# Residual output path of the second layer: early store of x, accumulating DMA for the attention result, smaller x pool, and small step-order edits

A Trainium2 kernel in Tile, reviewed for correctness before it was run.

## The reference

~~~python
import numpy as np
import jax
import jax.numpy as jnp
def _softmax(x, axis=-1):
    return jax.nn.softmax(x, axis=axis)
def _gelu(x):
    return jax.nn.gelu(x, approximate=True)
def _silu(x):
    return jax.nn.silu(x)
def _sigmoid(x):
    return jax.nn.sigmoid(x)
def _layernorm(x, axis=-1, eps=1e-5):
    m = jnp.mean(x, axis=axis, keepdims=True)
    v = jnp.var(x, axis=axis, keepdims=True)
    return (x - m) / jnp.sqrt(v + eps)
def _scatter_add(tgt, idx, src, axis=0):
    return tgt.at[idx].add(src)
def _segment_sum(src, seg, n):
    return jax.ops.segment_sum(src, seg, n)
kernel_name = 'mk_adj_preln_d2_adj_512_15693a'
def setup_inputs(seed: int = 0):
    np.random.seed(seed)
    _w = jnp.asarray
    def _rec_inputs():
        import jax
        import jax.numpy as jnp
        _gk = jax.random.key(seed)
        x = 7.22e-05 + 1 * jax.random.normal(jax.random.fold_in(_gk, 1), (128, 128, 512), jnp.float32)
        _w = (1.0 + jnp.arange(128, dtype=jnp.float32)) ** -0.5
        _w = _w / _w.mean()
        _pij = jnp.clip(0.125 * _w[:, None] * _w[None, :], 0.0, 1.0)
        _a = jax.random.uniform(jax.random.fold_in(_gk, 2), (128, 128)) < _pij
        _af = _a.astype(jnp.float32)
        adj = _af
        return x, adj
    x, adj = _rec_inputs()
    def _L0_gnn_setup():
        import jax, jax.numpy as jnp
        import numpy as np
        B, N, D = (8, 2048, 512)
        key = jax.random.key(seed)
        k1, k2, k3, k4, k5 = jax.random.split(key, 5)
        neuron_states = jax.random.normal(k1, (B, N, D), dtype=jnp.float32)
        adjacency = jax.random.randint(k2, (N, N), 0, 2).astype(jnp.float32)
        scale = 1.0 / np.sqrt(D)
        Wq = jax.random.normal(k3, (D, D), dtype=jnp.float32) * scale
        Wk = jax.random.normal(k4, (D, D), dtype=jnp.float32) * scale
        Wv = jax.random.normal(k5, (D, D), dtype=jnp.float32) * scale
        return {'neuron_states': neuron_states, 'adjacency': adjacency, 'Wq': Wq, 'Wk': Wk, 'Wv': Wv}
    _L0_gnn_all = _L0_gnn_setup()
    _L0_gnn_in = {k: v for k, v in _L0_gnn_all.items() if k in ('Wq', 'Wk', 'Wv', )}
    del _L0_gnn_all
    def _L1_gnn_setup():
        import jax, jax.numpy as jnp
        import numpy as np
        B, N, D = (4, 2048, 512)
        H, HD = (8, 64)
        key = jax.random.key(seed)
        ks = jax.random.split(key, 6)
        x = jax.random.normal(ks[0], (B, N, D), dtype=jnp.float32)
        adj = (jax.random.uniform(ks[1], (N, N)) < 0.1).astype(jnp.float32)
        adj = jnp.maximum(adj, jnp.eye(N, dtype=jnp.float32))
        s = 0.02
        Wq = jax.random.normal(ks[2], (D, H * HD), dtype=jnp.float32) * s
        Wk = jax.random.normal(ks[3], (D, H * HD), dtype=jnp.float32) * s
        Wv = jax.random.normal(ks[4], (D, H * HD), dtype=jnp.float32) * s
        bq = jnp.zeros((H * HD,), dtype=jnp.float32)
        bk = jnp.zeros((H * HD,), dtype=jnp.float32)
        bv = jnp.zeros((H * HD,), dtype=jnp.float32)
        return {'x': x, 'adj': adj, 'Wq': Wq, 'bq': bq, 'Wk': Wk, 'bk': bk, 'Wv': Wv, 'bv': bv}
    _L1_gnn_all = _L1_gnn_setup()
    _L1_gnn_in = {k: v for k, v in _L1_gnn_all.items() if k in ('Wq', 'bq', 'Wk', 'bk', 'Wv', 'bv', )}
    del _L1_gnn_all
    return {
        "x": x,
        "adj": adj,
        "L0_gnn_Wq": _L0_gnn_in["Wq"],
        "L0_gnn_Wk": _L0_gnn_in["Wk"],
        "L0_gnn_Wv": _L0_gnn_in["Wv"],
        "L1_gnn_Wq": _L1_gnn_in["Wq"],
        "L1_gnn_bq": _L1_gnn_in["bq"],
        "L1_gnn_Wk": _L1_gnn_in["Wk"],
        "L1_gnn_bk": _L1_gnn_in["bk"],
        "L1_gnn_Wv": _L1_gnn_in["Wv"],
        "L1_gnn_bv": _L1_gnn_in["bv"],
    }
def reference(x, adj, L0_gnn_Wq, L0_gnn_Wk, L0_gnn_Wv, L1_gnn_Wq, L1_gnn_bq, L1_gnn_Wk, L1_gnn_bk, L1_gnn_Wv, L1_gnn_bv):
    import jax
    import jax.numpy as jnp
    def _L0_gnn_ref(neuron_states, adjacency, Wq, Wk, Wv):
        import jax, jax.numpy as jnp
        import numpy as np
        B, N, D = (8, 2048, 512)
        q = jnp.einsum('bnd,ed->bne', neuron_states, Wq)
        k = jnp.einsum('bnd,ed->bne', neuron_states, Wk)
        v = jnp.einsum('bnd,ed->bne', neuron_states, Wv)
        rel = jnp.einsum('bnd,bmd->bnm', q, k)
        rel = adjacency.T[None, :, :] * rel
        rel = rel / jnp.linalg.norm(rel, axis=2, keepdims=True)
        return jnp.einsum('bnm,bmd->bnd', rel, v)
    def _L1_gnn_ref(x, adj, Wq, bq, Wk, bk, Wv, bv):
        import jax, jax.numpy as jnp
        import numpy as np
        B, N, D = (4, 2048, 512)
        H, HD = (8, 64)
        b, n, _ = x.shape
        q = (x @ Wq + bq).reshape(b, n, H, HD)
        k = (x @ Wk + bk).reshape(b, n, H, HD)
        v = (x @ Wv + bv).reshape(b, n, H, HD)
        scores = jnp.einsum('bihd,bjhd->bhij', q, k) / jnp.sqrt(jnp.float32(HD))
        mask = jnp.where(adj == 0, jnp.float32(-1000000000.0), jnp.float32(0.0))
        scores = scores + mask[None, None, :, :]
        weights = jax.nn.softmax(scores, axis=-1)
        out = jnp.einsum('bhij,bjhd->bihd', weights, v)
        return out.reshape(b, n, H * HD)
    h = jnp.maximum(_layernorm(x, axis=-1), 0.0)
    x = x + _L0_gnn_ref(h, adj, L0_gnn_Wq, L0_gnn_Wk, L0_gnn_Wv)
    h = jnp.maximum(_layernorm(x, axis=-1), 0.0)
    x = x + _L1_gnn_ref(h, adj, L1_gnn_Wq, L1_gnn_bq, L1_gnn_Wk, L1_gnn_bk, L1_gnn_Wv, L1_gnn_bv)
    return x
_drawn_inputs = setup_inputs
def setup_inputs(seed=0):
    import zlib
    import numpy as np
    out = dict(_drawn_inputs(seed))
    spreads = {'L1_gnn_bq': (0.0, 0.8), 'L1_gnn_bk': (0.0, 0.8), 'L1_gnn_bv': (0.0, 0.1)}
    factors = {'L1_gnn_Wq': 8.0, 'L1_gnn_Wk': 8.0}
    for name, (base, spread) in spreads.items():
        noise = np.random.default_rng([zlib.crc32(name.encode()), seed]).standard_normal(out[name].shape)
        drawn = base * np.exp(spread * noise) if base else spread * noise
        out[name] = jnp.asarray(drawn.astype(out[name].dtype))
    for name, factor in factors.items():
        out[name] = (out[name] * factor).astype(out[name].dtype)
    return out
~~~

## The kernel before

This version passed the check below.

~~~python
from contextlib import ExitStack
import concourse.bass as bass
import concourse.tile as tile
from concourse import mybir
from concourse.bass import ts
from concourse.masks import make_identity
from concourse._compat import with_exitstack
F32 = mybir.dt.float32
AF = mybir.ActivationFunctionType
ALU = mybir.AluOpType
AX = mybir.AxisListType
P = 128
G = 4
EPS = 1e-5
NEG = -1.0e9
@with_exitstack
def kernel_body(
    ctx: ExitStack,
    tc: tile.TileContext,
    x: bass.AP,
    adj: bass.AP,
    wq0: bass.AP,
    wk0: bass.AP,
    wv0: bass.AP,
    wq1: bass.AP,
    bq1: bass.AP,
    wk1: bass.AP,
    bk1: bass.AP,
    wv1: bass.AP,
    bv1: bass.AP,
    out: bass.AP,
):
    nc = tc.nc
    B, N, D = x.shape
    assert N == P and B % G == 0
    KD = D // P
    H, HD = 8, 64
    NH = KD
    NG = B // G
    HF = D // 2
    PSUM = bass.MemoryType.PSUM
    const = ctx.enter_context(tc.tile_pool(name="const", bufs=1))
    xpool = ctx.enter_context(tc.tile_pool(name="xpool", bufs=12))
    hpool = ctx.enter_context(tc.tile_pool(name="hpool", bufs=1))
    ppool = ctx.enter_context(tc.tile_pool(name="ppool", bufs=1))
    rpool = ctx.enter_context(tc.tile_pool(name="rpool", bufs=4))
    npool = ctx.enter_context(tc.tile_pool(name="npool", bufs=3))
    tpool = ctx.enter_context(tc.tile_pool(name="tpool", bufs=2))
    wpool = ctx.enter_context(tc.tile_pool(name="wpool", bufs=3))
    work = ctx.enter_context(tc.tile_pool(name="work", bufs=2))
    small = ctx.enter_context(tc.tile_pool(name="small", bufs=8))
    scratch = ctx.enter_context(
        tc.tile_pool(name="scratch", bufs=4, space=bass.MemoryType.DRAM)
    )
    ps_mm = ctx.enter_context(tc.tile_pool(name="ps_mm", bufs=4, space=PSUM))
    ps_s = ctx.enter_context(tc.tile_pool(name="ps_s", bufs=1, space=PSUM))
    ps_o = ctx.enter_context(tc.tile_pool(name="ps_o", bufs=2, space=PSUM))
    x_tiles = {}
    def load(g: int, b: int, queue):
        xb = xpool.tile([P, D], F32, tag="xb", name=f"xb_{g}_{b}")
        queue.dma_start(xb, x[g * G + b])
        x_tiles[g, b] = xb
    ident = const.tile([P, P], F32, tag="ident", name="ident")
    make_identity(nc, ident)
    ones = const.tile([P, 32], F32, tag="ones", name="ones")
    nc.vector.memset(ones, 1.0)
    mhalf = const.tile([P, G], F32, tag="mhalf", name="mhalf")
    nc.vector.memset(mhalf, -0.5)
    W11, W21, W22, T1, T2, T3, T4N = range(7)
    wc = {
        n: const.tile([P, 7, 2, HF], F32, tag=f"wc_{n}", name=f"wc_{n}") for n in ("a", "v0", "q", "k", "v1")
    }
    def sums(n: str, w12, eng):
        c = wc[n]
        eng.tensor_tensor(c[:, T1], w12, c[:, W11], ALU.subtract)
        eng.tensor_tensor(c[:, T2], c[:, W22], c[:, T1], ALU.subtract)
        eng.tensor_tensor(c[:, T3], c[:, W22], w12, ALU.subtract)
        eng.tensor_tensor(c[:, T4N], c[:, W21], c[:, T2], ALU.subtract)
    raw = {}
    for name, w, tag in (("q", wq0, "pq"), ("k", wk0, "pk"), ("v", wv0, "pv0")):
        raw[name] = ppool.tile([P, KD, D], F32, tag=tag, name=f"raw_{name}")
    for k in range(KD):
        for name, w, queue in (("q", wq0, nc.scalar), ("k", wk0, nc.sync)):
            queue.dma_start(raw[name][:, k, :], w[ts(k, P), :])
    for b in range(G):
        load(0, b, nc.sync)
    adj_sb = const.tile([P, P], F32, tag="adj", name="adj_sb")
    nc.sync.dma_start(adj_sb, adj)
    nc.sync.dma_start(raw["v"], wv0.rearrange("(k p) d -> p k d", p=P))
    mask = const.tile([P, P], F32, tag="mask", name="mask")
    bq_sb = const.tile([P, NH], F32, tag="bq", name="bq_sb")
    bk_sb = const.tile([P, NH], F32, tag="bk", name="bk_sb")
    bv_sb = const.tile([P, H * HD], F32, tag="bv", name="bv_sb")
    w12 = {}
    def place(n: str, m: int, ps, w12, copy):
        copy(wc[n][:, W11 if m < 2 else W21, m % 2, :], ps[:, 0:HF])
        copy(w12[:, m, :] if m < 2 else wc[n][:, W22, m % 2, :], ps[:, HF:D])
    def weights0(between):
        a12 = rpool.tile([P, 2, HF], F32, tag="r", name="a12")
        idle = ps_o.tile([P, P], F32, tag="po", name="idle")
        for _ in range(16):
            nc.tensor.transpose(idle, ident, ident)
        pa = [ps_mm.tile([P, D], F32, tag="mm", name=f"pa_{m}") for m in range(KD)]
        for k in range(KD):
            for m in range(KD):
                nc.tensor.matmul(
                    pa[m], lhsT=raw["q"][:, k, ts(m, P)], rhs=raw["k"][:, k, :],
                    start=(k == 0), stop=(k == KD - 1),
                )
            if k == KD - 2:
                between()
        for m in range(KD):
            place("a", m, pa[m], a12, nc.vector.tensor_copy)
        sums("a", a12, nc.vector)
    def weights_v0():
        v12 = rpool.tile([P, 2, HF], F32, tag="r", name="v12")
        for m in range(KD):
            pt = ps_mm.tile([P, KD, P], F32, tag="mm", name=f"pwv_{m}")
            for k in range(KD):
                nc.tensor.transpose(pt[:, k, :], raw["v"][:, k, ts(m, P)], ident)
            place("v0", m, pt.rearrange("p k e -> p (k e)"), v12, nc.scalar.copy)
        w12["v0"] = v12
        nc.vector.tensor_scalar(mask, adj_sb, 0.0, NEG, ALU.is_equal, ALU.mult)
    def load1():
        for name, w in (("q", wq1), ("k", wk1), ("v1", wv1)):
            wr = w.rearrange("(k p) d -> p k d", p=P)
            nc.gpsimd.dma_start(
                wc[name][:, W11 : W21 + 1].rearrange("p h k d -> p (h k) d"), wr[:, :, 0:HF]
            )
            nc.gpsimd.dma_start(wc[name][:, W22], wr[:, 2:4, HF:D])
            w12[name] = wpool.tile([P, 2, HF], F32, tag="wT", name=f"w12_{name}")
            nc.gpsimd.dma_start(w12[name], wr[:, 0:2, HF:D])
        nc.gpsimd.dma_start(bq_sb, bq1.rearrange("(e p) -> p e", p=P))
        nc.gpsimd.dma_start(bk_sb, bk1.rearrange("(e p) -> p e", p=P))
        nc.gpsimd.dma_start(bv_sb, bv1.partition_broadcast(P))
    class Weights1:
        def scale(self):
            SC = HD**-0.5
            nc.scalar.mul(wc["q"][:, 0:3], wc["q"][:, 0:3], SC)
            nc.scalar.mul(w12["q"], w12["q"], SC)
            nc.scalar.mul(bq_sb, bq_sb, SC)
        def sumw(self):
            sums("v0", w12["v0"], nc.gpsimd)
        def loadx(self):
            for b in range(G):
                load(2, b, nc.gpsimd)
        def sumq(self):
            sums("q", w12["q"], nc.vector)
        def sumk(self):
            sums("k", w12["k"], nc.vector)
        def sumv(self):
            sums("v1", w12["v1"], nc.gpsimd)
    EN = mybir.EngineType
    TB, BK = 4, 32
    def send_blocks(src, n: int, name: str):
        f = 8 * BK // n
        d = scratch.tile([n, P, TB, f], F32, tag=f"d{n}", name=f"d_{name}")
        nc.scalar.dma_start(d.rearrange("n p j f -> p n (j f)"), src.rearrange("p n j f -> p n (j f)"))
        return d
    def fetch_blocks(d, n: int, name: str):
        u = tpool.tile([P, n * TB, 8 * BK // n], F32, tag="u", name=f"u_{name}")
        dv = d.rearrange("n (i q) j f -> j q (n i) f", q=BK)
        for j in range(TB):
            nc.sync.dma_start(u[j * BK : (j + 1) * BK], dv[j])
        return u
    class Product:
        def __init__(self, layer, n: str, dest, turned: bool, bias=None, name: str = ""):
            self.h, self.c, self.dest, self.turned = layer, wc[n], dest, turned
            self.bias, self.name, self.ps, self.r = bias, name, {}, {}
        def quarter(self, i, j):
            if self.turned:
                return self.dest[:, 2 * j : 2 * j + 2, i * HF : (i + 1) * HF]
            return self.dest[:, 2 * i : 2 * i + 2, j * HF : (j + 1) * HF]
        def mm(self, bank: str, w: int, xs, first: bool):
            if first:
                self.ps[bank] = ps_mm.tile([P, 2, HF], F32, tag="mm", name=f"{self.name}_{bank}")
            ps = self.ps[bank]
            for m in range(2):
                for k in range(2):
                    ws, xk = self.c[:, w, k, :], xs[:, k, :]
                    lhsT, rhs = (ws[:, ts(m, P)], xk) if self.turned else (xk[:, ts(m, P)], ws)
                    nc.tensor.matmul(
                        ps[:, m, :], lhsT=lhsT, rhs=rhs,
                        start=first and m == 0 and k == 0, stop=k == 1, skip_group_check=True,
                    )
            return ps
        def copy(self, to, ps, j):
            if self.bias is None:
                nc.scalar.copy(to, ps)
            elif self.turned:
                for m in range(2):
                    nc.scalar.activation(
                        to[:, m, :], ps[:, m, :], AF.Identity,
                        bias=self.bias[:, 2 * j + m : 2 * j + m + 1],
                    )
            else:
                row = self.bias[:, j * HF : (j + 1) * HF]
                nc.vector.tensor_tensor(to, ps, row[:, None, :].to_broadcast([P, 2, HF]), ALU.add)
        def keep(self, key: str, ps, j):
            self.r[key] = rpool.tile([P, 2, HF], F32, tag="r", name=f"{self.name}_{key}")
            self.copy(self.r[key], ps, j)
        def add(self, i, j, ps, key: str):
            nc.vector.tensor_tensor(self.quarter(i, j), ps, self.r.pop(key), ALU.add)
        def P1(self):
            self.keep("r1", self.mm("x", W11, self.h.x11, True), 0)
        def P2(self):
            self.add(0, 0, self.mm("y", W21, self.h.x12, True), "r1")
        def P5(self):
            self.keep("r5", self.mm("z", T1, self.h.s[0], True), 1)
        def P6(self):
            self.keep("r2", self.mm("x", T2, self.h.s[1], False), 1)
        def P3(self):
            self.add(0, 1, self.mm("z", W22, self.h.s[3], False), "r2")
        def P7(self):
            self.add(1, 1, self.mm("x", T3, self.h.s[2], False), "r5")
        def P4(self):
            self.copy(self.quarter(1, 0), self.mm("x", T4N, self.h.x22, False), 0)
    class Layer:
        n: int
        def __init__(self, g: int):
            n, self.g = self.n, g
            self.mv = small.tile([P, G, 2], F32, tag=f"mv{n}", bufs=2, name=f"mv{n}_{g}")
            self.rstd = small.tile([P, G], F32, tag=f"rstd{n}", bufs=2, name=f"rstd{n}_{g}")
            self.shift = small.tile([P, G], F32, tag=f"shift{n}", bufs=2, name=f"shift{n}_{g}")
            self.half, self.d, self.u = {}, {}, {}
        def load(self, b):
            if (self.g, b) not in x_tiles:
                load(self.g, b, nc.gpsimd)
        def stat(self, b):
            n, g = self.n, self.g
            st = small.tile([P, 6], F32, tag=f"st{n}", name=f"st{n}_{g}_{b}")
            nc.vector.bn_stats(st, x_tiles[g, b])
            nc.vector.bn_aggr(self.mv[:, b, :], st)
        def inv(self, i):
            two = slice(2 * i, 2 * i + 2)
            mean, rstd, shift = self.mv[:, two, 0], self.rstd[:, two], self.shift[:, two]
            nc.gpsimd.tensor_scalar(rstd, self.mv[:, two, 1], EPS, None, ALU.add)
            nc.gpsimd.tensor_tensor(rstd, rstd, mhalf[:, 0:2], ALU.pow)
            nc.gpsimd.tensor_scalar(shift, mean, -1.0, None, ALU.mult)
            nc.gpsimd.tensor_tensor(shift, shift, rstd, ALU.mult)
        def hn(self, i):
            n, g = self.n, self.g
            hn = npool.tile([P, 2, TB, KD, BK], F32, tag="e", name=f"hn{n}_{g}_{i}")
            for r in range(2):
                b = 2 * i + r
                nc.scalar.activation(
                    hn[:, r], x_tiles[g, b].rearrange("p (k j q) -> p j k q", j=TB, q=BK), AF.Relu,
                    bias=self.shift[:, b : b + 1], scale=self.rstd[:, b : b + 1],
                )
            self.d[i] = send_blocks(hn.rearrange("p n j k q -> p n j (k q)"), 2, f"h{n}_{g}_{i}")
        def rd(self, i):
            self.u[i] = fetch_blocks(self.d.pop(i), 2, f"h{self.n}_{self.g}_{i}")
        def T(self, i):
            half = self.half_tile(i)
            nc.vector.transpose(
                half.rearrange("p k (t i) -> p t k i", i=BK),
                self.u.pop(i).rearrange("p t (k q) -> p t k q", q=BK),
            )
        def hn_pe(self, i):
            hn = npool.tile([P, 2, KD, P], F32, tag="e", name=f"hn_{i}")
            for r in range(2):
                b = 2 * i + r
                nc.scalar.activation(
                    hn[:, r].rearrange("p k q -> p (k q)"), x_tiles[self.g, b], AF.Relu,
                    bias=self.shift[:, b : b + 1], scale=self.rstd[:, b : b + 1],
                )
            self.d[i] = hn
        def turn_pe(self, i):
            half, hn = self.half_tile(i), self.d.pop(i)
            for r in range(2):
                pt = ps_o.tile([P, KD, P], F32, tag="po", name=f"pt_{2 * i + r}")
                for k in range(KD):
                    nc.tensor.transpose(pt[:, k, :], hn[:, r, k, :], ident)
                nc.scalar.copy(half[:, :, ts(r, P)], pt)
        def half_tile(self, i):
            n, g = self.n, self.g
            half = hpool.tile([P, KD, HF], F32, tag=f"h{n}{i}", name=f"h{n}_{g}_{i}")
            self.half[i] = half
            if i == 0:
                self.x11, self.x12 = half[:, 0:2, :], half[:, 2:4, :]
            else:
                self.x21, self.x22 = half[:, 0:2, :], half[:, 2:4, :]
            return half
        def sumA(self):
            n, g = self.n, self.g
            self.s = {
                i: hpool.tile([P, 2, HF], F32, tag=f"s{n}{i}", name=f"s{n}_{g}_{i}")
                for i in ((0, 1, 2, 3) if n == 0 else (0, 1, 3))
            }
            if n:
                self.s[2] = self.x21
            nc.vector.tensor_tensor(self.s[0], self.x21, self.x22, ALU.add)
            nc.vector.tensor_tensor(self.s[1], self.s[0], self.x11, ALU.subtract)
        def sumB(self):
            nc.vector.tensor_tensor(self.s[3], self.x12, self.s[1], ALU.subtract)
            nc.vector.tensor_tensor(self.s[2], self.x11, self.x21, ALU.subtract)
        def turned(self, k, b):
            return self.half[b // 2][:, k, ts(b % 2, P)]
    class Layer0(Layer):
        n = 0
        def start(self):
            g = self.g
            self.gT = ppool.tile([P, KD, G * P], F32, tag="pgv", name=f"gT_{g}")
            self.v = ppool.tile([P, G, D], F32, tag="pv0", name=f"v0_{g}")
            self.po = {}
            self.G = Product(self, "a", self.gT, True, name=f"pg_{g}")
            self.V = Product(self, "v0", self.v, False, name=f"pv0_{g}")
        def R(self):
            pr = ps_o.tile([P, G, P], F32, tag="po", name=f"pr_{self.g}")
            for b in range(G):
                for k in range(KD):
                    nc.tensor.matmul(
                        pr[:, b, :], lhsT=self.turned(k, b), rhs=self.gT[:, k, ts(b, P)],
                        start=(k == 0), stop=(k == KD - 1),
                    )
            self.pr = pr
        def mask_rel(self):
            pr = self.pr
            self.rel = work.tile([P, G, P], F32, tag="rel", bufs=1, name=f"rel_{self.g}")
            nc.vector.tensor_tensor(
                self.rel, pr, adj_sb[:, None, :].to_broadcast([P, G, P]), ALU.mult
            )
        def square(self):
            self.sq = rpool.tile([P, G, P], F32, tag="r", name=f"sq_{self.g}")
            nc.scalar.activation(
                self.sq.rearrange("p c (b q) -> p b c q", q=BK),
                self.rel.rearrange("p b (c q) -> p b c q", q=BK),
                AF.Square,
            )
        def N(self):
            pn = self.V.ps["y"].rearrange("p m (b q) -> p (m b) q", q=BK)[:, 0:G, :]
            for c in range(TB):
                nc.tensor.matmul(
                    pn[c * BK : (c + 1) * BK, :, :], lhsT=ones, rhs=self.sq[:, c, :],
                    start=True, stop=True, skip_group_check=True,
                )
        def norms(self):
            self.rn = small.tile([P, G], F32, tag="rn", name=f"rn_{self.g}")
            sums = small.tile([P, G, BK], F32, tag="sums", bufs=1, name=f"sums_{self.g}")
            nc.vector.transpose(sums.rearrange("p b q -> p (b q)"), self.V.ps["y"].rearrange("p m h -> p (m h)")[:, 0:P])
            nc.gpsimd.tensor_tensor(self.rn, sums[:, :, 0], mhalf, ALU.pow)
        def O(self, b):
            po = ps_o.tile([P, D], F32, tag="po", name=f"po0_{self.g}_{b}")
            nc.tensor.matmul(po, lhsT=self.rel[:, b, :], rhs=self.v[:, b, :], start=True, stop=True)
            self.po[b] = po
        def xO(self, b):
            po = self.po.pop(b)
            xb = x_tiles[self.g, b]
            nc.vector.scalar_tensor_tensor(xb, po, self.rn[:, b : b + 1], xb, ALU.mult, ALU.add)
    class Layer1(Layer):
        n = 1
        def start(self):
            g = self.g
            self.qT = ppool.tile([P, NH, G * P], F32, tag="pq", name=f"qT_{g}")
            self.kT = ppool.tile([P, NH, G * P], F32, tag="pk", name=f"kT_{g}")
            self.Q = Product(self, "q", self.qT, True, bq_sb, name=f"pq_{g}")
            self.K = Product(self, "k", self.kT, True, bk_sb, name=f"pk_{g}")
            self.rs, self.wT, self.ps, self.nmax, self.po, self.e = {}, {}, {}, {}, {}, {}
            self.half_s = {}
            self.dw, self.uw, self.total, self.do, self.uo = {}, {}, {}, {}, {}
        def start_v(self):
            self.v = ppool.tile([P, G, D], F32, tag="pgv", name=f"v1_{self.g}")
            self.V = Product(self, "v1", self.v, False, bv_sb, name=f"pv1_{self.g}")
        def S(self, b):
            g = self.g
            if b == 1 or (b == 3 and g == NG - 1):
                half = [ps_o.tile([P, NH, P], F32, tag="po", name=f"pso_{g}_{r}") for r in range(2)]
            else:
                pss = ps_s.tile([P, 2, NH, P], F32, tag="ps", name=f"pss_{g}_{b}")
                half = [pss[:, r] for r in range(2)]
                self.ps[b] = pss.rearrange("p r k j -> p (r k) j")
            self.half_s[b] = half
            for k in range(NH):
                for r in range(2):
                    rows = slice(r * HD, (r + 1) * HD)
                    nc.tensor.matmul(
                        half[r][:, k, :],
                        lhsT=self.qT[rows, k, ts(b, P)], rhs=self.kT[rows, k, ts(b, P)],
                        start=True, stop=True,
                    )
        def mk(self, b):
            self.add_mask(b)
            self.mx(b)
        def add_mask(self, b):
            sc = self.ps[b]
            nc.vector.tensor_tensor(sc, sc, mask[:, None, :].to_broadcast([P, H, P]), ALU.add)
        def mx(self, b):
            g, sc = self.g, self.ps[b]
            self.nmax[b] = small.tile([P, H], F32, tag="nmax", bufs=2, name=f"nmax_{g}_{b}")
            nc.vector.tensor_reduce(self.nmax[b], sc, AX.X, ALU.max, negate=True)
        def ex(self, b):
            g, sc, nmax = self.g, self.ps.pop(b), self.nmax.pop(b)
            self.total[b] = small.tile([P, H], F32, tag="total", bufs=4, name=f"total_{g}_{b}")
            e = npool.tile([P, TB, H, BK], F32, tag="e", name=f"e_{g}_{b}")
            for i in range(H):
                nc.scalar.activation(
                    e[:, :, i, :], sc[:, i, :].rearrange("p (j q) -> p j q", q=BK), AF.Exp,
                    bias=nmax[:, i : i + 1], accum_out=self.total[b][:, i : i + 1],
                )
            self.dw[b] = send_blocks(e.rearrange("p j h q -> p (j h q)").rearrange(
                "p (n j f) -> p n j f", n=1, j=TB), 1, f"w_{g}_{b}")
        def wr(self, b):
            self.uw[b] = fetch_blocks(self.dw.pop(b), 1, f"w_{self.g}_{b}")
        def wt(self, b):
            g = self.g
            self.rs[b] = small.tile([P, H], F32, tag="rs", bufs=8, name=f"rs_{g}_{b}")
            nc.vector.reciprocal(self.rs[b], self.total.pop(b))
            self.wT[b] = wpool.tile([P, H, P], F32, tag="wT", name=f"wT_{g}_{b}")
            nc.vector.transpose(
                self.wT[b].rearrange("p h (t i) -> p t h i", i=BK),
                self.uw.pop(b).rearrange("p t (h q) -> p t h q", q=BK),
            )
        def ex_h(self, b, r):
            g, sc, nmax = self.g, self.half_s[b][r], self.nmax[b]
            if r == 0:
                self.total[b] = small.tile([P, H], F32, tag="total", bufs=4, name=f"total_{g}_{b}")
                self.e[b] = npool.tile([P, TB, H, BK], F32, tag="e", name=f"e_{g}_{b}")
            e = self.e[b]
            for k in range(NH):
                i = r * NH + k
                nc.scalar.activation(
                    e[:, :, i, :], sc[:, k, :].rearrange("p (j q) -> p j q", q=BK), AF.Exp,
                    bias=nmax[:, i : i + 1], accum_out=self.total[b][:, i : i + 1],
                )
            if r == 1:
                self.dw[b] = send_blocks(self.e.pop(b).rearrange("p j h q -> p (j h q)").rearrange(
                    "p (n j f) -> p n j f", n=1, j=TB), 1, f"w_{g}_{b}")
        def exC(self, b):
            self.ex_h(b, 0)
        def exD(self, b):
            self.ex_h(b, 1)
        def mk_r(self, b, r):
            sc = self.half_s[b][r]
            nc.vector.tensor_tensor(sc, sc, mask[:, None, :].to_broadcast([P, NH, P]), ALU.add)
            if r == 0:
                self.nmax[b] = small.tile([P, H], F32, tag="nmax", bufs=2, name=f"nmax_{self.g}_{b}")
            nc.vector.tensor_reduce(
                self.nmax[b][:, r * NH : (r + 1) * NH], sc, AX.X, ALU.max, negate=True
            )
        def ex_r(self, b, r):
            g, sc, nmax = self.g, self.half_s[b][r], self.nmax[b]
            if r == 0:
                self.total[b] = small.tile([P, H], F32, tag="total", bufs=4, name=f"total_{g}_{b}")
                self.e[b] = npool.tile([P, H, P], F32, tag="e", name=f"en_{g}_{b}")
            for i in range(r * NH, (r + 1) * NH):
                nc.scalar.activation(
                    self.e[b][:, i, :], sc[:, i - r * NH, :], AF.Exp,
                    bias=nmax[:, i : i + 1], accum_out=self.total[b][:, i : i + 1],
                )
        def tw(self, b):
            g = self.g
            self.wT[b] = wpool.tile([P, H, P], F32, tag="wT", name=f"wT_{g}_{b}")
            for r in range(2):
                pt = ps_mm.tile([P, NH, P], F32, tag="mm", name=f"pw_{g}_{b}_{r}")
                for k in range(NH):
                    nc.tensor.transpose(pt[:, k, :], self.e[b][:, r * NH + k, :], ident)
                nc.scalar.copy(self.wT[b][:, r * NH : (r + 1) * NH, :], pt)
            self.rs[b] = small.tile([P, H], F32, tag="rs", bufs=8, name=f"rs_{g}_{b}")
            nc.vector.reciprocal(self.rs[b], self.total.pop(b))
        def An(self, b):
            wT, self.po[b] = self.wT.pop(b), []
            parts = 2 if b == G - 1 else 1
            n = NH // parts
            for t in range(parts):
                pool, tag = (ps_mm, "mm") if b % 2 else (ps_o, "po")
                po = pool.tile([P, 2 * n * HD], F32, tag=tag, name=f"pn1_{self.g}_{b}_{t}")
                for k in range(n):
                    for r in range(2):
                        i = 2 * (t * n + k) + r
                        nc.tensor.matmul(
                            po[:, ts(2 * k + r, HD)], lhsT=wT[:, r * NH + t * n + k, :],
                            rhs=self.v[:, b, ts(i, HD)], start=True, stop=True,
                        )
                self.po[b].append(po)
        def fin(self, b):
            g, xb, rs, pos = self.g, x_tiles.pop((self.g, b)), self.rs.pop(b), self.po.pop(b)
            o = work.tile([P, D], F32, tag="o", name=f"o_{g}_{b}")
            n = NH // len(pos)
            for t, po in enumerate(pos):
                cols = slice(2 * t * n * HD, 2 * (t + 1) * n * HD)
                nc.vector.tensor_tensor(
                    o[:, cols].rearrange("p (k r d) -> p k r d", k=n, r=2),
                    po.rearrange("p (k r d) -> p k r d", k=n, r=2),
                    rs.rearrange("p (r k) -> p k r", r=2)[:, t * n : (t + 1) * n, :, None].to_broadcast(
                        [P, n, 2, HD]
                    ),
                    ALU.mult,
                )
                (nc.vector if b >= G - 2 else nc.gpsimd).tensor_tensor(
                    xb[:, cols], xb[:, cols], o[:, cols], ALU.add
                )
                (nc.scalar if b == G - 2 else nc.sync).dma_start(out[g * G + b][:, cols], xb[:, cols])
        def mkA(self, b):
            self.mk_r(b, 0)
        def mkB(self, b):
            self.mk_r(b, 1)
        def exA(self, b):
            self.ex_r(b, 0)
        def exB(self, b):
            self.ex_r(b, 1)
        def A(self, i):
            for b in range(2 * i, 2 * i + 2):
                wT = self.wT.pop(b)
                po = ps_o.tile([P, NH, P], F32, tag="po", name=f"po1_{self.g}_{b}")
                for k in range(NH):
                    for r in range(2):
                        nc.tensor.matmul(
                            po[r * HD : (r + 1) * HD, k, :],
                            lhsT=self.v[:, b, ts(2 * k + r, HD)], rhs=wT[:, r * NH + k, :],
                            start=True, stop=True,
                        )
                self.po[b] = po
        def oc(self, i):
            g = self.g
            oT = npool.tile([P, 2, TB, NH, BK], F32, tag="e", name=f"oT_{g}_{i}")
            for n in range(2):
                nc.scalar.copy(oT[:, n], self.po.pop(2 * i + n).rearrange("p k (j q) -> p j k q", q=BK))
            self.do[i] = send_blocks(oT.rearrange("p n j k q -> p n j (k q)"), 2, f"o_{g}_{i}")
        def rdo(self, i):
            self.uo[i] = fetch_blocks(self.do.pop(i), 2, f"o_{self.g}_{i}")
        def ot(self, i):
            g, u = self.g, self.uo.pop(i)
            for n in range(2):
                b = 2 * i + n
                xb = x_tiles.pop((g, b))
                o = work.tile([P, NH, TB, BK], F32, tag="o", name=f"o_{g}_{b}")
                nc.vector.transpose(
                    o.rearrange("p k t q -> p t k q"),
                    u[:, n * TB : (n + 1) * TB].rearrange("p t (k q) -> p t k q", q=BK),
                )
                heads = o.rearrange("p k t q -> p k (t q)").rearrange("p k (r d) -> p k r d", r=2)
                nc.vector.tensor_tensor(
                    heads, heads,
                    self.rs.pop(b).rearrange("p (r k) -> p k r", r=2)[:, :, :, None].to_broadcast(
                        [P, NH, 2, HD]
                    ),
                    ALU.mult,
                )
                nc.gpsimd.tensor_tensor(xb, xb, o.rearrange("p k t q -> p (k t q)"), ALU.add)
                nc.gpsimd.dma_start(out[g * G + b], xb)
    FIRST = """
        m.sumA m.sumB m.start f.stat0 f.stat1 f.inv0 m.G.P1 m.G.P2 f.stat2 f.stat3 f.inv1 w.sumw m.G.P5 f.hn0 f.rd0 m.G.P6
        w.scale m.G.P3 m.V.P1 f.hn1 f.rd1 w.sumv w.loadx m.G.P7 m.V.P2 w.sumq m.G.P4 m.V.P5
        m.R m.mask_rel m.square f.T0 m.V.P6 m.V.P3 m.N m.norms m.V.P7 m.O0 m.xO0 m.O1 m.xO1 n.stat0 n.stat1
        n.inv0 m.V.P4 n.hn0 n.rd0 f.T1 f.start f.G.P1 f.sumA m.O2 m.xO2 m.O3 m.xO3 n.stat2 n.stat3 n.inv1
        f.G.P5 f.sumB f.G.P6 n.hn1 n.rd1 f.G.P3 f.G.P7 n.T0 f.G.P2 f.G.P4 w.sumk n.T1 n.start
    """.split()
    SECOND = """
        l.Q.P1 l.sumA l.Q.P2 l.sumB l.K.P1 l.K.P2 l.Q.P5 l.Q.P6 f.load0 f.load1 l.Q.P3 l.K.P5 l.K.P6 l.Q.P7
        l.K.P3 l.K.P7 l.S0 l.mk0 f.load2 f.load3 l.Q.P4 l.K.P4 l.ex0 l.wr0 m.V.P1 f.stat0 f.stat1 f.inv0
        m.V.P2 m.V.P5 m.R m.mask_rel m.square f.stat2 f.stat3 f.inv1 m.V.P6 l.S1 m.N l.S2 l.mkA1 m.norms l.exC1
        l.mkB1 l.exD1 l.wr1 l.wt0 m.V.P3 l.add_mask2 m.V.P7 m.O0 m.xO0 m.O1 m.xO1 n.stat0 n.stat1 n.inv0
        m.V.P4 l.mx2 n.hn0 n.rd0 l.exC2 l.exD2 l.wr2 l.start_v l.V.P1 m.O2 m.xO2 m.O3 m.xO3 n.stat2 n.stat3 n.inv1
        l.V.P2 l.wt1 l.V.P5 n.hn1 n.rd1 l.V.P6
        l.V.P3 n.T0 l.V.P7 l.S3 l.A0 l.mk3 l.oc0 l.wt2 l.V.P4 l.ex3 n.T1 n.start
    """.split()
    ORDER = """
        l.Q.P1 p.rdo0 l.sumA l.Q.P2 p.wr3 m.hn0 l.sumB l.K.P1 m.rd0 l.K.P2 p.ot0 l.Q.P5 l.Q.P6 m.hn1 m.rd1
        l.Q.P3 l.Q.P7 p.wt3 m.T0 l.K.P5 l.K.P6 l.Q.P4 f.load0 f.load1 l.K.P3
        l.K.P7 m.T1 m.sumA m.sumB m.start m.G.P1 l.K.P4 m.G.P2 l.S0 p.A1 l.mk0 p.oc1 p.rdo1 m.G.P5 m.G.P6
        l.ex0 l.wr0 m.G.P3 m.V.P1 m.G.P7 p.ot1 m.V.P2 f.stat0 f.stat1 f.inv0 m.G.P4 m.V.P5
        l.wt0 f.load2 f.load3 m.R m.mask_rel m.square m.V.P6 l.S1 m.N l.S2 l.mkA1 m.norms l.exC1 l.mkB1 l.exD1
        l.wr1 m.V.P3 l.add_mask2 m.V.P7 m.O0 m.xO0 m.O1 m.xO1 n.stat0 n.stat1 n.inv0 m.V.P4 l.mx2
        n.hn0 n.rd0 l.exC2 l.exD2 l.wr2 l.start_v l.V.P1 m.O2 m.xO2 m.O3 m.xO3 n.stat2 n.stat3 n.inv1
        l.V.P2 l.wt1 l.V.P5 n.hn1 n.rd1 l.V.P6 f.stat2 f.stat3 f.inv1
        l.V.P3 n.T0 l.V.P7 l.S3 l.A0 l.mk3 l.oc0 l.wt2 l.V.P4 l.ex3 n.T1 n.start
    """.split()
    LAST = """
        l.Q.P1 p.rdo0 l.sumA l.Q.P2 p.wr3 l.sumB l.K.P1 l.K.P2 p.ot0 l.Q.P5 l.Q.P6 l.Q.P3 p.wt3 l.K.P5 l.K.P6
        p.A1 p.oc1 p.rdo1 l.K.P3 l.Q.P7 l.S0 l.mk0 l.K.P7 l.ex0 l.wr0 l.Q.P4 p.ot1 l.K.P4 l.S1 l.mkA1 l.exC1
        l.start_v l.V.P1 l.mkB1 l.exD1 l.wr1 l.V.P2 l.wt0 l.V.P5 l.S2 l.S3 l.add_mask2 l.mx2 l.exA2 l.exB2 l.V.P6
        l.mkA3 l.exA3 l.V.P3 l.V.P7 l.tw2 l.wt1 l.mkB3 l.exB3 l.V.P4 l.An0 l.fin0 l.An1 l.fin1 l.tw3 l.An2 l.fin2
        l.An3 l.fin3
    """.split()
    def run(order, **who):
        for step in order:
            name, *path = step.split(".")
            at = who.get(name)
            if at is None:
                continue
            if len(path) == 2:
                getattr(getattr(at, path[0]), path[1])()
            elif path[0][-1].isdigit():
                getattr(at, path[0][:-1])(int(path[0][-1]))
            else:
                getattr(at, path[0])()
    with tc.manual_schedule(engines={EN.PE, EN.SP, EN.Pool, EN.DVE, EN.Activation}):
        p, l, m = None, None, Layer0(0)
        for b in range(G):
            m.stat(b)
        m.inv(0)
        m.inv(1)
        for b in range(G):
            load(1, b, nc.gpsimd)
        load1()
        m.hn_pe(0)
        m.hn_pe(1)
        f = Layer0(1)
        weights0(lambda: m.turn_pe(0))
        m.turn_pe(1)
        weights_v0()
        for g in range(NG):
            n = Layer1(g)
            if g:
                f = Layer0(g + 1) if g + 1 < NG else None
            run((FIRST, SECOND, ORDER)[min(g, 2)], p=p, l=l, m=m, n=n, f=f, w=Weights1())
            p, l, m = l, n, f
        run(LAST, p=p, l=l)
_INS = [
    "x", "adj", "L0_gnn_Wq", "L0_gnn_Wk", "L0_gnn_Wv",
    "L1_gnn_Wq", "L1_gnn_bq", "L1_gnn_Wk", "L1_gnn_bk", "L1_gnn_Wv", "L1_gnn_bv",
]
def kernel(**inputs):
    import numpy as _np
    import concourse.bacc as _bacc
    import concourse.tile as _tile
    from concourse import mybir as _mybir
    from concourse.bass_utils import run_bass_kernel_spmd as _run
    nc = _bacc.Bacc("TRN2", target_bir_lowering=False, num_devices=1)
    arrays, args = {}, []
    for name in _INS:
        a = _np.ascontiguousarray(inputs[name])
        arrays[f"in_{name}_dram"] = a
        args.append(
            nc.dram_tensor(f"in_{name}_dram", a.shape, _mybir.dt.from_np(a.dtype), kind="ExternalInput").ap()
        )
    shape = inputs["x"].shape
    out = nc.dram_tensor("out_0_dram", shape, _mybir.dt.float32, kind="ExternalOutput").ap()
    with _tile.TileContext(nc) as tc:
        kernel_body(tc, *args, out)
    r = _run(nc, [arrays], core_ids=[0])
    return r.results[0]["out_0_dram"]
~~~

## The change

The x tile of a group used to stay in SBUF until the attention output of the second layer was ready to be added. Now `hn` of layer 1 stores x to `out` as soon as the normalised copy is made, and `ot` adds the attention result to DRAM with `accum_op=ALU.add`. This removes the Pool add and frees x tiles two groups earlier, so `xpool` shrinks from 12 to 8 slots and the early `w.loadx` goes away. The last group keeps its x tile and still finishes in `fin`, and `LAST` issues `l.V.P6` a little sooner.

~~~diff
--- before.py
+++ after.py
@@ -39,9 +39,9 @@
     NG = B // G
     HF = D // 2
     PSUM = bass.MemoryType.PSUM
     const = ctx.enter_context(tc.tile_pool(name="const", bufs=1))
-    xpool = ctx.enter_context(tc.tile_pool(name="xpool", bufs=12))
+    xpool = ctx.enter_context(tc.tile_pool(name="xpool", bufs=8))
     hpool = ctx.enter_context(tc.tile_pool(name="hpool", bufs=1))
     ppool = ctx.enter_context(tc.tile_pool(name="ppool", bufs=1))
     rpool = ctx.enter_context(tc.tile_pool(name="rpool", bufs=4))
     npool = ctx.enter_context(tc.tile_pool(name="npool", bufs=3))
@@ -247,8 +247,11 @@
                     hn[:, r], x_tiles[g, b].rearrange("p (k j q) -> p j k q", j=TB, q=BK), AF.Relu,
                     bias=self.shift[:, b : b + 1], scale=self.rstd[:, b : b + 1],
                 )
             self.d[i] = send_blocks(hn.rearrange("p n j k q -> p n j (k q)"), 2, f"h{n}_{g}_{i}")
+            if n and g < NG - 1:
+                for b in range(2 * i, 2 * i + 2):
+                    nc.gpsimd.dma_start(out[g * G + b], x_tiles.pop((g, b)))
         def rd(self, i):
             self.u[i] = fetch_blocks(self.d.pop(i), 2, f"h{self.n}_{self.g}_{i}")
         def T(self, i):
             half = self.half_tile(i)
@@ -521,9 +524,8 @@
         def ot(self, i):
             g, u = self.g, self.uo.pop(i)
             for n in range(2):
                 b = 2 * i + n
-                xb = x_tiles.pop((g, b))
                 o = work.tile([P, NH, TB, BK], F32, tag="o", name=f"o_{g}_{b}")
                 nc.vector.transpose(
                     o.rearrange("p k t q -> p t k q"),
                     u[:, n * TB : (n + 1) * TB].rearrange("p t (k q) -> p t k q", q=BK),
@@ -535,13 +537,12 @@
                         [P, NH, 2, HD]
                     ),
                     ALU.mult,
                 )
-                nc.gpsimd.tensor_tensor(xb, xb, o.rearrange("p k t q -> p (k t q)"), ALU.add)
-                nc.gpsimd.dma_start(out[g * G + b], xb)
+                nc.gpsimd.dma_start(out[g * G + b], o.rearrange("p k t q -> p (k t q)"), accum_op=ALU.add)
     FIRST = """
         m.sumA m.sumB m.start f.stat0 f.stat1 f.inv0 m.G.P1 m.G.P2 f.stat2 f.stat3 f.inv1 w.sumw m.G.P5 f.hn0 f.rd0 m.G.P6
-        w.scale m.G.P3 m.V.P1 f.hn1 f.rd1 w.sumv w.loadx m.G.P7 m.V.P2 w.sumq m.G.P4 m.V.P5
+        w.scale m.G.P3 m.V.P1 f.hn1 f.rd1 w.sumv m.G.P7 m.V.P2 w.sumq m.G.P4 m.V.P5
         m.R m.mask_rel m.square f.T0 m.V.P6 m.V.P3 m.N m.norms m.V.P7 m.O0 m.xO0 m.O1 m.xO1 n.stat0 n.stat1
         n.inv0 m.V.P4 n.hn0 n.rd0 f.T1 f.start f.G.P1 f.sumA m.O2 m.xO2 m.O3 m.xO3 n.stat2 n.stat3 n.inv1
         f.G.P5 f.sumB f.G.P6 n.hn1 n.rd1 f.G.P3 f.G.P7 n.T0 f.G.P2 f.G.P4 w.sumk n.T1 n.start
     """.split()
@@ -567,9 +568,9 @@
     """.split()
     LAST = """
         l.Q.P1 p.rdo0 l.sumA l.Q.P2 p.wr3 l.sumB l.K.P1 l.K.P2 p.ot0 l.Q.P5 l.Q.P6 l.Q.P3 p.wt3 l.K.P5 l.K.P6
         p.A1 p.oc1 p.rdo1 l.K.P3 l.Q.P7 l.S0 l.mk0 l.K.P7 l.ex0 l.wr0 l.Q.P4 p.ot1 l.K.P4 l.S1 l.mkA1 l.exC1
-        l.start_v l.V.P1 l.mkB1 l.exD1 l.wr1 l.V.P2 l.wt0 l.V.P5 l.S2 l.S3 l.add_mask2 l.mx2 l.exA2 l.exB2 l.V.P6
+        l.start_v l.V.P1 l.mkB1 l.exD1 l.wr1 l.V.P2 l.wt0 l.V.P5 l.S2 l.S3 l.add_mask2 l.V.P6 l.mx2 l.exA2 l.exB2
         l.mkA3 l.exA3 l.V.P3 l.V.P7 l.tw2 l.wt1 l.mkB3 l.exB3 l.V.P4 l.An0 l.fin0 l.An1 l.fin1 l.tw3 l.An2 l.fin2
         l.An3 l.fin3
     """.split()
     def run(order, **who):
~~~

## The check

The check is the build for the chip, then a run in the instruction-level simulator with its race detector on. The run must end, and the outputs must be finite and agree with the reference within bounds. The ways it can end:

A. it passes
B. a data race: two accesses to the same memory (SBUF, PSUM or DRAM) that nothing orders, a PSUM bank conflict among them
C. a semaphore race: a wait that different increments can meet, or an increment or clear that is not ordered with a wait and can change what the wait sees
D. deadlock or hang: instructions wait on each other for ever, whether the build finds the cycle, the simulator stops, or the run times out
E. NaN or inf turns up in an output or on the way
F. wrong values: finite, but they differ from the reference by more than the check allows
G. a read of memory that was never written or still holds another tile's data, or an access out of bounds
H. the build refuses the kernel: no space, an operand or instruction that the hardware rules do not allow, or a check of the builder such as low-precision accumulation
I. the chip stops the program with an error

## The review, before the run

**x slots.** Eight slots hold two groups.
- Groups 0 and 1 fill them before `FIRST`.
- `n.hn0` and `n.hn1` in `FIRST` pop all of group 0. The first new tiles are (2,0) to (2,3), from `f.load0` to `f.load3` in `SECOND`.
- In trip g, `f` loads group g+1 into the slots of g-1, whose last users (`xO`, `bn_stats`, the Relu and the new store) all stand in trip g-1. Every wait points backwards in program order, so there is no slot cycle.
- `if (self.g, b) not in x_tiles` makes the loads in `SECOND` happen once `w.loadx` is gone.

**Use after pop.** `n.stat`, `m.xO` and the Relu of tile b all precede the pop in `hn`. `n.hn0` pops only b = 0, 1, while `m.xO2` and `m.xO3` touch 2, 3. Layer 0 is excluded by `if n`. Group 31 is excluded by `g < NG - 1`, so `fin` still finds its tile. `ot` runs only for groups 0 to 30, as `p`, and each of those was stored.

**Store, then accumulate, on `out`.** This deserves the least trust. The Trainium skill's DMA page ("DMA: Bandwidth & Descriptors") warns that an accumulate reads and later writes its bytes, and that sharing a queue does not order it behind an earlier write.
- Groups 0 to 29: the store of (g,b) is in trip g. In trip g+1 four Pool loads take exactly the four slots of group g, so Pool waits for all four stores to complete. The accumulate follows on Pool in trip g+2. It is ordered even without tracking of `out`.
- Group 30: `f` is None in trip 31, so no load reuses its slots, and the order rests on dependency tracking of `out` or on reuse of DMA lanes. The Pool DMAs after the store of (30,0) are three more stores, four accumulates for group 29, then the accumulate of (30,0).
- That is eight later. If Pool DMAs rotate over the eight software lanes, each accumulate lands on the lane of its own store. The old kernel already issued long unbroken runs of Pool DMAs (four loads, then the whole of `load1`) under the same detector, so lane reuse appears to be ordered. A residual risk remains.

**Accumulate form.** It is issued from `nc.gpsimd`, and the same page allows accumulation during DMA only on that path. Source and destination are both fp32 [128, 512]. `o.rearrange("p k t q -> p (k t q)")` is contiguous and in the column order the old add used. No destination element repeats. `out` is written before it is read, so no NaN enters.

**`o` tiles.** There are two slots. The accumulate reads `o` after the DVE multiply, and the next `ot` or `fin` that takes the slot waits for that DMA. The DMA depends only on work that stands earlier in program order, so there is no cycle.

**Store against other x readers.** The store only reads xb, as do the Relu and the statistics. Nothing writes xb after `xO` in these groups, since the in-place Pool add is gone.

**`LAST` reorder.** `l.V.P6` still follows `l.S3` on PE, so PE order is unchanged. On DVE its bias copy now precedes `mx2`. It needs P6 on PE, behind S3, which waits for `exC1` and `exD1` to free the `po` slots; both are earlier on ACT. `rpool` holds r5 and r2 out of four slots. Bank x was already copied out by P1, and the matmul with `first=False` accumulates as before.

**Numerics.** The result is still x plus the scaled attention output, one fp32 add per element. Masks, norms and softmax are untouched.

**Space.** SBUF use falls by 8 KiB per partition, and no PSUM tile is added.

Chances: A 82%, B 8%, C 1%, D 2%, E 1%, F 2%, G 1%, H 2%, I 1%.

Forecast: A

## The result

The version passed the check. It also gave the right result on a Trainium2 chip.

## An earlier try

An earlier version of this change deadlocked:

~~~text
DeadlockException: Deadlock detected!
Tile xb_2_0_401 (needed by I-402, InstDMACopy from kernel.py::61) is waiting for a slot of tag 'xb' of pool 'xpool' (bufs=8); all of that tag's slots are held by xb_0_0_121, xb_0_1_123, xb_0_2_125, xb_0_3_127, xb_1_0_161, xb_1_1_163, xb_1_2_165, xb_1_3_167.
Tile po0_0_2_533 (needed by I-534, InstMatmult from kernel.py::347) is waiting for a slot of tag 'po' of pool 'ps_o' (bufs=2); all of that tag's slots are held by po0_0_0_483, po0_0_1_486.
If the tiles on a line above must be live at the same time, raise bufs= for their tag or give some of them another tag.
  line 630, in kernel: with _tile.TileContext(nc) as tc:
~~~

From that version to this one:

~~~diff
--- before.py
+++ after.py
@@ -541,7 +541,7 @@
                 nc.gpsimd.dma_start(out[g * G + b], o.rearrange("p k t q -> p (k t q)"), accum_op=ALU.add)
     FIRST = """
         m.sumA m.sumB m.start f.stat0 f.stat1 f.inv0 m.G.P1 m.G.P2 f.stat2 f.stat3 f.inv1 w.sumw m.G.P5 f.hn0 f.rd0 m.G.P6
-        w.scale m.G.P3 m.V.P1 f.hn1 f.rd1 w.sumv w.loadx m.G.P7 m.V.P2 w.sumq m.G.P4 m.V.P5
+        w.scale m.G.P3 m.V.P1 f.hn1 f.rd1 w.sumv m.G.P7 m.V.P2 w.sumq m.G.P4 m.V.P5
         m.R m.mask_rel m.square f.T0 m.V.P6 m.V.P3 m.N m.norms m.V.P7 m.O0 m.xO0 m.O1 m.xO1 n.stat0 n.stat1
         n.inv0 m.V.P4 n.hn0 n.rd0 f.T1 f.start f.G.P1 f.sumA m.O2 m.xO2 m.O3 m.xO3 n.stat2 n.stat3 n.inv1
         f.G.P5 f.sumB f.G.P6 n.hn1 n.rd1 f.G.P3 f.G.P7 n.T0 f.G.P2 f.G.P4 w.sumk n.T1 n.start
~~~

## Which parts matter

Each of these was run through the same check:

- the change without its part at lines 43 to 43 (from `xpool = ctx.enter_context(tc.tile_pool(name="xpool", bufs=12))`) of the kernel before: passed the check
- the change without its part at lines 251 to 251 (from `def rd(self, i):`) of the kernel before: produced NaN or inf ("output 0 (128, 128, 512): relative error nan (under 2e-2 is asked for); farthest at (0, 0, 0): nan for -0.22840431332588196; 8126464 of 8388608 elements are not finite")

## Why

**x slots.** With `bufs=8` the pool holds two groups. In code order, `xb_0_*` and `xb_1_*` are loaded first and become the holders. In the earlier try, `w.loadx` came next, in the second line of `FIRST`, asking Pool for `xb_2_0`.

The last users of `xb_0_0` come later still. `n.hn0`, in the fourth line, issues its store `nc.gpsimd.dma_start(out[g * G + b], x_tiles.pop((g, b)))`, on Pool again. The block keeps every engine's order (`tc.manual_schedule` names Pool), so Pool waited for work queued behind its own wait.

The second line of the message follows from this. `po0_0_0` and `po0_0_1` (`m.O0`, `m.O1`) precede `po0_0_2` (`m.O2`) and are freed by `m.xO0` and `m.xO1`. Those need `self.rn` from `m.norms`, which is Pool work after `w.loadx`.

Dropping `w.loadx` is the only difference to the version that passed. Group 2 is now loaded by `f.load0` to `f.load3` in `SECOND`, after `n.hn0` and `n.hn1` of `FIRST`. In every later trip except the last, which loads nothing, the four loads take the slots of a group that was stored one trip before.

The version that keeps `bufs=12` also passed, so the smaller pool is not needed for correctness. Twelve slots together with `w.loadx` and the new stores were not run.

**The store makes the accumulate legal.** `accum_op=ALU.add` reads `out` first. Without the stores in `hn`, the run reported 8126464 bad elements. One group is 4 × 128 × 512 = 262144 elements, and 31 groups give exactly 8126464. So every element of groups 0 to 30 depended on the store. Group 31 stayed finite, because `fin` writes it plainly.

**Store before accumulate.** In this version the loads of trip g+1 take the four slots of group g, so Pool waits there for the stores of group g. The accumulates follow on Pool in trip g+2. That covers groups 0 to 29 even if Tile does not track `out`.

Group 30 has no such load, since `f` is None in trip 31. From the store of (30,0) to its accumulate, Pool issues three more stores and four accumulates of group 29, so the accumulate is the eighth DMA after it.

The run with twelve slots adds something here. There, if the slots are handed out in rotation, the loads in trip g+2 reuse the slots of group g, and `p.ot0` and `p.ot1` stand before the loads that take the matching slots (`f.load0` and `f.load1`, then `f.load2` and `f.load3`). Slot reuse would then not order each store before its accumulate, as it does not for group 30 in this version, yet the check passed both. Something else satisfies the check: tracking of `out`, reuse of DMA lanes, or a detector that takes the DMAs of one queue as ordered. No run separates these.

**x tile lifetime.** The store reads `xb` after `xO` wrote it, and Tile orders that through the tile. Pool gains no new kind of wait, because `n.inv0` on Pool already needs the statistics taken after `xO`. No one writes `xb` afterwards in groups 0 to 30, since the in-place add of `ot` is gone.

**The accumulate's operands.** It is issued from `nc.gpsimd`, both sides are fp32, and `o.rearrange("p k t q -> p (k t q)")` is the view the old add used. The two `o` slots are refilled only after the DMA that reads them.

**`LAST`.** `l.V.P6` keeps its place after `l.S3` on PE. Its bias add on DVE now precedes `mx2`. `S3` waits on `exC1` and `exD1`, both earlier on ACT than `exA2`, so no cycle forms. A version without this edit was not run.

## On a chip

The Trainium skill's page on DMA bandwidth and descriptors says an accumulate reads its destination and writes it later with nothing holding the bytes, and that a shared queue does not order two DMAs. A simulator pass alone therefore leaves open whether each store has landed first on silicon. The chip run shown gave the right result, but one run cannot tell a real wait for group 30 from a favourable gap in time.

## The review in hindsight

The forecast was right. Two steps decided it: the slot count ("Every wait points backwards in program order, so there is no slot cycle") and the walk from store to load to accumulate for groups 0 to 29. The first is what the earlier try violated, by one step placed too early. "`out` is written before it is read, so no NaN enters" is confirmed by the run without the stores.

The weak step is group 30: "so lane reuse appears to be ordered". The old runs of Pool DMAs show at most that reuse of a lane passes the detector; that this store and its accumulate share a lane was assumed. The review did mark the risk as residual. The pass itself, which includes group 30, gives better support, and so does the run with twelve slots if its slots rotate, but the mechanism stays open.

## What to carry to other kernels

When a pool shrinks, place every early load against the last user of the slot it will take, and follow what that user waits for back to the engine that issues the load. In the earlier try, a prefetch on Pool ahead of Pool's own releasing store deadlocked. When an SBUF add becomes an accumulating DMA, name for every tile, the last trips included, the plain write that initialises the destination and the wait that orders it. Count the tiles that take the other path, as 31 groups against one did here.
